# A change to a kernel

A Trainium2 kernel in raw Bass. Each change is traced through the code before it is run; then its result is given, and at the end why.

## The inputs

From the reference program:

~~~python
kernel_name = 'mk_adj_preln_d2_adj_r2_e2e5a5'
~~~

The reference program's inputs, by name, type and shape:

~~~text
x: float32 [32, 256, 128]
adj: float32 [256, 256]
L0_gnn_W1: float32 [128, 128]
L0_gnn_b1: float32 [128]
L0_gnn_W2: float32 [128, 128]
L0_gnn_b2: float32 [128]
L1_gnn_Wg0: float32 [128, 128]
L1_gnn_bg0: float32 [128]
L1_gnn_Wg1: float32 [128, 128]
L1_gnn_bg1: float32 [128]
L1_gnn_Wih: float32 [4, 512, 128]
L1_gnn_Whh: float32 [4, 512, 128]
L1_gnn_bih: float32 [4, 512]
L1_gnn_bhh: float32 [4, 512]
~~~

## The kernel

This version passes the check below. Parts that the changes do not touch are left out, as marked.

~~~python
from contextlib import ExitStack
import concourse.bass as bass
from concourse import mybir
F32 = mybir.dt.float32
BF16 = mybir.dt.bfloat16
ALU = mybir.AluOpType
ACT = mybir.ActivationFunctionType
AX = mybir.AxisListType
P = 128
TINY = 1e-30
E2_MIN = 1e-20
SEED = 1e-15
BIG = 1e15
MINOR_MIN = 1e-25
EPS = 1e-5
N_SKIP = 4
GATE = {"i": 0, "f": 1, "g": 2, "o": 3}
def gnn_kernel(nc, x, adj, W1, b1, W2, b2, Wg0, bg0, Wg1, bg1, Wih, Whh, bih, bhh, out):
    BATCH, N, D = x.shape
    NB = N // P
    K = N - 1
    WIDE_STEPS = P - 1
    CH = 16
    STEPS = N // 2
    ROWS = P // 2
    LANES = N // ROWS
    NCH = STEPS // CH
    WIDTH = (64, 128, 64)
    PTS = max(WIDTH)
    FINE = PTS // LANES
    SPAN = 4.0
    SWEEPS = len(WIDTH)
    CUTS = N // 16 - 1
    PAIRS = BATCH // 2
    GROUPS = BATCH // 4
    SLOTS = 4
    PHASE = {p: [(p, t, None) for t in range(p)] for p in range(2, N_SKIP + 1)}
    PHASE[1] = [(1, 0, 0), (1, 0, 1)]
    SETS = PAIRS // SLOTS
    UNITS = []
    for r in range(SETS + 1):
        for p in range(1, N_SKIP + 1):
            gr = r if p <= 2 else r - 1
            if 0 <= gr < SETS:
                UNITS += [(gr, un, q) for un in PHASE[p] for q in range(SLOTS)]
    NU = len(UNITS)
    W3 = N // 3
    SIX = ((W3 + 1) // 2, W3 // 2)
    assert D == P and NB == 2
    with ExitStack() as ctx:
        def sb(name, shape, dt=F32):
            return ctx.enter_context(nc.sbuf_tensor(name, shape, dt))
        def sem(name):
            return ctx.enter_context(nc.semaphore(name))
        bank = [ctx.enter_context(nc.psum_tensor(f"bank{i}", [P, 512], F32)) for i in range(8)]
        ident = sb("ident", [P, NB, N]); below = sb("below", [P, NB, N]); ones = sb("ones", [P, P])
# ... lines 57 to 61 left out
        X = sb("X", [P, NB, BATCH, D])
        H = sb("H", [P, NB, BATCH, D])
        O = sb("O", [P, NB, BATCH, D])
        W1s = sb("W1s", [P, D]); W2s = sb("W2s", [P, D]); Wg0s = sb("Wg0s", [P, D]); Wg1s = sb("Wg1s", [P, D])
        bias_col = sb("bias_col", [P, 2])
        bias_row = sb("bias_row", [1, 2, D])
        gate_in = sb("gate_in", [P, 2, N_SKIP, 4]); gate_b = sb("gate_b", [P, N_SKIP, 4])
        Wl = sb("Wl", [P, 2, N_SKIP, 4, D])
        WlT = sb("WlT", [P, 2, N_SKIP, 4, D])
        adj_sb = sb("adj_sb", [P, NB, N]); adjT = sb("adjT", [P, NB, N])
        rowsum_T = sb("rowsum_T", [1, N])
        stats = sb("stats", [P, NB, BATCH, 6]); mv = sb("mv", [P, NB, BATCH, 2]); rstd = sb("rstd", [P, NB, BATCH])
        stats2 = sb("stats2", [P, NB, BATCH, 6]); mv2 = sb("mv2", [P, NB, BATCH, 2]); rstd2 = sb("rstd2", [P, NB, BATCH])
        A = sb("A", [P, NB, N]); V = sb("V", [P, NB, N]); tmp = sb("tmp", [P, NB, N])
        deg = sb("deg", [P, 2]); rs = sb("rs", [P, 2]); dg = sb("dg", [P, 2]); dinv = sb("dinv", [P, 2]); pos = sb("pos", [P, 2])
        drow = sb("drow", [P, N]); sq = sb("sq", [P, 2])
        root = sb("root", [P, 1]); half = sb("half", [P, 1]);
        NG = sb("NG", [P, N, 2]); RC = sb("RC", [P, N, 2]); sh = sb("sh", [P, N])
        junk2 = sb("junk2", [P, 2, N])
        y = sb("y", [P, 2]); ym = sb("ym", [P, 2]); tm = sb("tm", [P, 2]); pc = sb("pc", [P, 2]); ncp = sb("ncp", [P, 2])
        xm = sb("xm", [P, 2]); cx = sb("cx", [P, 2]); zc = sb("zc", [P, 2]); sy = sb("sy", [P, 2]); yb = sb("yb", [P, 2]); vt = sb("vt", [P, 2])
# ... lines 83 to 85 left out
        RT = sb("RT", [P, NB, N]); MT = sb("MT", [P, NB, N]); Rm = sb("Rm", [P, NB, N])
# ... lines 87 to 95 left out
        R = o_rows[:, 18:22].rearrange("p r n -> p (r n)").rearrange("p (b k j) -> p b k j", b=NB, j=2)
# ... lines 97 to 105 left out
        SEGS = 4 * (N // CH)
# ... lines 107 to 120 left out
        w_rows = Wl[:].rearrange("p i k g d -> p (i k g d)").rearrange("p (r n) -> p r n", n=512)
        aggs, hid = w_rows[:, 0:2], w_rows[:, 2:4]
        b2bc = sb("b2bc", [P, D]); bg0m = sb("bg0m", [P, NB, D]); bg1m = sb("bg1m", [P, N])
        bg1row = sb("bg1row", [1, D])
        third = Wl[:].rearrange("p i k g d -> p (i k g d)")[:, 0:2 * 3 * 2 * SLOTS * W3].rearrange("p (e t a w) -> p e t a w", e=2, t=3, a=2 * SLOTS)
        HT = O[:].rearrange("p b a d -> p (b a d)").rearrange("p (a n) -> p a n", n=N)
        h_rows = H[:].rearrange("p b a d -> p (b a d)").rearrange("p (r n) -> p r n", n=N)
        gates = h_rows[:, 0:4 * SLOTS].rearrange("p (q g) n -> p q g n", g=4)
        cell, hst, ig, tc = (h_rows[:, (4 + i) * SLOTS:(5 + i) * SLOTS] for i in range(4))
        S = {n: sem(n) for n in """x_in adj_in w_in b_in lw_in consts dve_link colsum deg_rdy root0 diag_rdy drow_rdy lap_rdy
            lt_rdy adjT_rdy adjT_cp wlt_ps wlt_cp biases
            x_ready xrow_ready sig_ready root_ready g1_ready y_part y01_ready y0_ready y1_ready half_ready pb_ready p_ready c_ready
            xm_ready ym_ready vt_ready v_ready kc_ready ncp_ready sy_ready yb_ready t_ready s_ready prow_ready cx_ready gq_ready w_ready z_ready upd0 upd1 s_hist d0_ready seed_rdy half_upd
            ln_stats ln_root ln_rstd ln_norm
            wy_act wy_pool wy_pe poly_half sgn_ready chg_ready sweep_ps sweep_used ends_in ends_ps down_cp loc_in loc_ps sgn_carry
            z_norm z_root z_signed zt_ps zt_cp u_ps u_cp
            hT_ps hT_cp hw_ps hw_cp l0_agg l0_hids l1_y_ps l1_z_ps l0_o l0_os l0_y l0_x ln2_stats ln2_root ln2_norm ln2_relu
            l1_agg l1_aggs l1_y l1_ys l1_agg2 l1_agg2s l1_z l1_zs bgm_ps
            third_rdy gate_ps gate_act cell_rdy tanh_rdy h_rdy ig_rdy tr_ps out_add out_dma""".split()}
        block = ctx.enter_context(nc.Block())
        def halves(t):
            return t.rearrange("p (b n) -> p b n", b=NB)
        def window(c, p, t, part):
            if part is not None:
                return HT[:, 2 * c + part:2 * c + part + 1, :]
            if p == 2:
                return HT[:, 2 * c:2 * c + 2, t * P:(t + 1) * P]
            if p == 3:
                q = c % SLOTS
                return third[:, c // SLOTS % 2, t, 2 * q:2 * q + 2, :]
            o = (t % 2) * P
            return HT[:, 2 * c:2 * c + 2, o + t // 2:o + P:2]
        def sixth(rows, t, s):
            r, i = (3 * s + t) % 2, (3 * s + t) // 2
            return HT[:, rows, r * P + i:r * P + i + 3 * (SIX[s] - 1) + 1:3]
        def gate_at(p, q, i):
            n = 256 if p == 1 else 2 * (N // p)
            if p == 4:
                return bank[2 * q][:, n * i:n * (i + 1)]
            return bank[2 * q + i // 2][:, 256 * (i % 2):256 * (i % 2) + n]
        @block.sync
        def _(sp):
            sp.dma_start(adj_sb[:], adj.rearrange("(b p) n -> p b n", p=P)).then_inc(S["adj_in"], 16)
            xv = x.rearrange("a (p b) d -> p b a d", b=NB)
            for b in range(NB):
                sp.dma_start(X[:, b], xv[:, b]).then_inc(S["x_in"], 16)
            for t, w in ((W1s, W1), (W2s, W2), (Wg0s, Wg0), (Wg1s, Wg1)):
                sp.dma_start(t[:], w).then_inc(S["w_in"], 16)
# ... lines 169 to 185 left out
        def _(pool):
            g = nc.gpsimd
            for t, val in ((ident, 0.0), (ones, 1.0), (below, 1.0)):
                g.memset(t[:], val).then_inc(S["consts"], 1)
            pool.wait_ge(S["consts"], 3)
            g.affine_select(out=ident[:], in_=ident[:], compare_op=ALU.not_equal, fill=1.0, base=0,
                            pattern=[[P, NB], [-1, N]], channel_multiplier=1).then_inc(S["consts"], 1)
            g.affine_select(out=below[:], in_=below[:], compare_op=ALU.is_gt, fill=0.0, base=0,
                            pattern=[[P, NB], [-1, N]], channel_multiplier=1).then_inc(S["consts"], 1)
            for t, val in ((NG, 0.0), (RC, -1.0), (V, 0.0), (sgn, 1.0)):
                g.memset(t[:], val).then_inc(S["consts"], 1)
            g.iota(fine[:], pattern=[[1, FINE]], base=0, channel_multiplier=0, allow_small_or_imprecise_dtypes=True).then_inc(S["consts"], 1)
            g.iota(tau_row[:], pattern=[[2 * ROWS, LANES], [0, 2], [2, ROWS]], base=1 - N, channel_multiplier=0, allow_small_or_imprecise_dtypes=True).then_inc(S["consts"], 1)
            for i, o in enumerate((0, ROWS)):
                pool.wait_ge(S["consts"], 11 + 2 * i)
                g.iota(grid[o:o + ROWS], pattern=[[1, WIDTH[0]]], base=0, channel_multiplier=WIDTH[0], allow_small_or_imprecise_dtypes=True).then_inc(S["consts"], 1)
                pool.wait_ge(S["consts"], 12 + 2 * i)
                g.iota(tau_col[o:o + ROWS], pattern=[[2 * ROWS, LANES]], base=1 - N, channel_multiplier=2, allow_small_or_imprecise_dtypes=True).then_inc(S["consts"], 1)
            pool.wait_ge(S["consts"], 15)
            for o in range(2):
                for i in range(2):
                    g.tensor_copy(sel[:, o, i], ident[:, 0, o * ROWS:(o + 1) * ROWS]).then_inc(S["consts"], 1)
            pool.wait_ge(S["consts"], 19)
            g.tensor_tensor(fold[:], sel[:, 0], sel[:, 1], ALU.add).then_inc(S["consts"], 1)
            g.tensor_copy(R[:, :, 0:K, 1], ident[:, :, 1:N]).then_inc(S["consts"], 1)
            for k in range(K):
                c0 = k + 1
                b0 = 0 if k < P - 1 else 1
                w = 2 - b0
                pb = NG[:, k, 0:1]
                x, bs = R[:, b0:2, k, 0], slice(b0, 2)
                last = k + 1 == K
                pool.wait_ge(S["x_ready"], k + 1)
                if not last:
                    g.tensor_tensor(xm[:, bs], x, below[:, bs, c0], ALU.mult).then_inc(S["xm_ready"], 1)
                    pool.wait_ge(S["y1_ready"], k + 1)
# ... lines 222 to 230 left out
                    g.tensor_tensor(tm[:, bs], yb[:, bs], RC[:, k, 0:1].to_broadcast([P, w]), ALU.mult).then_inc(S["t_ready"], 1)
                    g.tensor_tensor(kc[:], pb, RC[:, k, 1:2], ALU.mult).then_inc(S["kc_ready"], 1)
                else:
                    pool.wait_ge(S["pb_ready"], k + 1)
                if k:
                    pool.wait_ge(S["v_ready"], k)
                g.tensor_tensor(vt[:, bs], ident[:, bs, c0], pb.to_broadcast([P, w]), ALU.mult).then_inc(S["vt_ready"], 1)
                pool.wait_ge(S["vt_ready"], k + 1)
                g.tensor_tensor(V[:, bs, k], x, vt[:, bs], ALU.subtract).then_inc(S["v_ready"], 1)
            def wy(i):
                act, me = S["wy_act"], S["wy_pool"]
                if i == 0:
                    pool.wait_ge(act, 1)
                    pool.wait_ge(S["v_ready"], K)
                    for b in range(NB):
                        ins = g.tensor_tensor(Vh[:, b], V[:, b], sc[:], ALU.mult)
                    ins.then_inc(me, 1)
                elif i == 1:
                    pool.wait_ge(act, 2)
                    g.affine_select(out=Pm[:], in_=Gs[:], compare_op=ALU.is_gt, fill=0.0, base=0,
                                    pattern=[[-P, NB], [1, N]], channel_multiplier=-1).then_inc(me, 1)
                elif i == 2:
                    pool.wait_ge(act, 4)
                    g.tensor_tensor(RT[:], ident[:], PmT[:], ALU.subtract).then_inc(me, 1)
                    g.tensor_tensor(MT[:], ident[:], PmT[:], ALU.add).then_inc(me, 1)
                elif i < 17 and i % 2 == 1:
                    r = (i - 3) // 2
                    pool.wait_ge(act, 5 + 3 * r)
                    g.tensor_tensor(IP[:], ident[:], Pm[:], ALU.add).then_inc(me, 1)
                elif i == 18:
                    pool.wait_ge(act, 27)
                    g.tensor_tensor(Yn[:], Yn[:], ident[:], ALU.add).then_inc(me, 1)
                    pool.wait_ge(me, 12)
                    g.tensor_tensor(Yn[:], Yn[:], ident[:], ALU.add).then_inc(me, 1)
                elif i == 21:
                    pool.wait_ge(act, 30)
                    g.tensor_tensor(QTp[:].rearrange("p b (r i) -> p b i r", r=2), QT[:].rearrange("p b (i r) -> p b i r", r=2),
                                    ident[:].rearrange("p b (i r) -> p b i r", r=2), ALU.add).then_inc(me, 1)
# ... lines 269 to 280 left out
        @block.scalar
        def _(act):
            a = nc.scalar.activation
            act.wait_ge(S["adjT_rdy"], 1)
            for j in range(NB):
                a(adjT[:, j].rearrange("p (r b i) -> p b i r", r=2, b=NB), bank[6][:, j * N:(j + 1) * N].rearrange("p (b i r) -> p b i r", b=NB, r=2),
                  ACT.Copy).then_inc(S["adjT_cp"], 1)
            act.wait_ge(S["deg_rdy"], 1)
            a(sq[:], deg[:], ACT.Sqrt).then_inc(S["root0"], 1)
            for k in range(K):
                c0 = k + 1
                bs = slice(0 if k < P - 1 else 1, 2)
                last = k + 1 == K
                act.wait_ge(S["sig_ready"], k + 1)
                a(root[:], bank[0][:, 0:1], ACT.Sqrt, scale=4.0).then_inc(S["root_ready"], 1)
                if not last:
                    act.wait_ge(S["p_ready"], k + 1)
                    act.wait_ge(S["c_ready"], k + 1)
                    a(ncp[:, bs], pc[:, bs], ACT.Identity, scale=RC[:, k, 1:2]).then_inc(S["ncp_ready"], 1)
                act.wait_ge(S["s_ready" if last else "gq_ready"], k + 1)
                a(sh[:, k:k + 1], bank[7 if k % 2 == 0 else 1][:, 0:1], ACT.Copy).then_inc(S["s_hist"], 1)
                if k == P + 64:
                    act.wait_ge(S["ln_stats"], 1)
                    a(rstd[:], mv[:, :, :, 1], ACT.Sqrt).then_inc(S["ln_root"], 1)
            act.wait_ge(S["c_ready"], K)
            a(sc[:], RC[:, :, 1], ACT.Sqrt, scale=-1.0).then_inc(S["wy_act"], 1)
            def evac(dst, src, scale=1.0):
                a(dst[:], halves(bank[src][:]), ACT.Copy, scale=scale).then_inc(S["wy_act"], 1)
            def wy(i):
                if 1 <= i <= 21:
                    act.wait_ge(S["wy_pe"], i)
                if i == 1:
                    evac(Gs, 1); evac(VT, 2)
                elif i == 2:
                    evac(PmT, 1)
                elif 3 <= i <= 16:
                    if i % 2 == 1:
                        act.wait_ge(S["wy_pool"], 4 + (i - 3) // 2)
                        evac(Pm, 1); evac(PmT, 2)
                    else:
                        evac(RT, 3)
                elif i == 17:
                    evac(Rm, 1)
                elif i == 18:
                    evac(Yn, 2, -1.0)
                elif i == 19:
                    evac(RT, 1)
                elif i == 20:
                    evac(RVT, 2)
                elif i == 21:
                    evac(QT, 1, -1.0)
            for s in range(SWEEPS):
                w = WIDTH[s]
                for c in range(NCH):
# ... lines 335 to 348 left out
                    if 22 <= u < 24:
                        for q in range(4):
                            act.wait_ge(S["wlt_ps"], 4 * (u - 22) + q + 1)
                            a(WlT[:, u - 22, q], bank[4 + q % 2][:].rearrange("p (g d) -> p g d", g=4), ACT.Copy).then_inc(S["wlt_cp"], 1)
                act.wait_ge(S["ends_ps"], s + 1)
                a(down[:, :, 0:w], bank[6][:, 0:2 * w].rearrange("p (i w) -> p i w", w=w), ACT.Copy).then_inc(S["down_cp"], 1)
            for c in range(PAIRS + 1):
                if c < PAIRS:
                    act.wait_ge(S["hT_ps"], c + 1)
                    if c >= 2:
                        act.wait_ge(S["hw_ps"], c - 1)
                    a(aggs[:, c % 2], bank[2 + c % 2][:], ACT.Relu).then_inc(S["hT_cp"], 1)
                if c >= 1:
                    e = c - 1
                    act.wait_ge(S["hw_ps"], e + 1)
                    a(H[:, :, 2 * e:2 * e + 2].rearrange("p b a d -> p a b d"), bank[4 + e % 2][:].rearrange("p (a b d) -> p a b d", a=2, b=NB),
                      ACT.Copy).then_inc(S["hw_cp"], 1)
            act.wait_ge(S["z_norm"], 1)
            a(zn[:], ssq[:], ACT.Sqrt).then_inc(S["z_root"], 1)
            act.wait_ge(S["zt_ps"], 1)
            a(Zk[:], halves(bank[1][:]), ACT.Copy).then_inc(S["zt_cp"], 1)
            act.wait_ge(S["u_ps"], 1)
            a(U[:], halves(bank[2][:]), ACT.Copy).then_inc(S["u_cp"], 1)
            act.wait_ge(S["u_ps"], 2)
            a(UT[:], halves(bank[3][:]), ACT.Copy).then_inc(S["u_cp"], 1)
            for c in range(PAIRS + 5):
                if c < PAIRS:
                    act.wait_ge(S["l0_agg"], c + 1)
                    if c >= 2:
                        act.wait_ge(S["l0_o"], c - 1)
                    a(hid[:, c % 2], bank[c % 2][:], ACT.Relu, bias=bias_col[:, 0:1]).then_inc(S["l0_hids"], 1)
                if c >= 4 and c % 2 == 0 and (c - 4) // 2 < GROUPS:
                    gr = (c - 4) // 2
                    act.wait_ge(S["ln2_stats"], gr + 1)
                    a(rstd2[:, :, 4 * gr:4 * gr + 4], mv2[:, :, 4 * gr:4 * gr + 4, 1], ACT.Sqrt).then_inc(S["ln2_root"], 1)
                if c >= 6 and c % 2 == 0:
                    gr = (c - 6) // 2
                    for e in (2 * gr, 2 * gr + 1):
                        act.wait_ge(S["ln2_norm"], e + 1)
                        a(H[:, :, 2 * e:2 * e + 2], H[:, :, 2 * e:2 * e + 2], ACT.Relu).then_inc(S["ln2_relu"], 1)
            for c in range(PAIRS):
                act.wait_ge(S["l1_agg"], c + 1)
                a(aggs[:, c % 2], bank[c % 2][:], ACT.Copy).then_inc(S["l1_aggs"], 1)
                act.wait_ge(S["l1_ys"], c + 1)
                a(H[:, :, 2 * c:2 * c + 2], H[:, :, 2 * c:2 * c + 2], ACT.Relu).then_inc(S["l1_y"], 1)
            for c in range(PAIRS):
                act.wait_ge(S["l1_agg2"], c + 1)
                a(aggs[:, c % 2], bank[4 + c % 2][:], ACT.Copy).then_inc(S["l1_agg2s"], 1)
                act.wait_ge(S["l1_zs"], c + 1)
                v = HT[:, 2 * c:2 * c + 2]
                a(v, v, ACT.Relu).then_inc(S["l1_z"], 1)
            for u in range(NU + 1):
                if u < NU:
# ... lines 402 to 418 left out
        def _(pe):
            mm = nc.tensor.matmul
            idf = ident[:, 0, 0:P]
            def mm256(dst, L, R):
                for m in range(NB):
                    for b in range(NB):
                        last = mm(bank[dst][:, m * N:(m + 1) * N], L[:, b, m * P:(m + 1) * P], R[:, b, :], start=(b == 0), stop=(b == 1))
                return last
            def tr256(dst, src):
                for b in range(NB):
                    for j in range(NB):
                        last = nc.tensor.transpose(bank[dst][:, j * N + b * P:j * N + (b + 1) * P], src[:, b, j * P:(j + 1) * P], idf)
                return last
            pe.wait_ge(S["adj_in"], 16)
            pe.wait_ge(S["consts"], 5)
            for b in range(NB):
                for j in range(NB):
# ... lines 436 to 439 left out
                    last = mm(bank[0][:, j:j + 1], adj_sb[:, b, j * P:(j + 1) * P], ones[:, 0:1], start=(b == 0), stop=(b == 1))
            last.then_inc(S["colsum"], 1)
            pe.wait_ge(S["diag_rdy"], 1)
            for b in range(NB):
                last = mm(bank[1][:, 0:N], ones[:], tmp[:, b, :], start=(b == 0), stop=(b == 1))
            last.then_inc(S["drow_rdy"], 1)
            pe.wait_ge(S["lap_rdy"], 1)
            tr256(2, A).then_inc(S["lt_rdy"], 1)
            pe.wait_ge(S["half_upd"], 1)
            pe.wait_ge(S["consts"], 21)
            mm(bank[2][:, 0:1], ident[:, 0, 0:1].to_broadcast([P, P]), A[:, 0, 0:1], start=True, stop=True).then_inc(S["d0_ready"], 1)
            for k in range(K):
                c0 = k + 1
                bl = (0, 1) if k < P - 1 else (1,)
                last = k + 1 == K
                xb, sb_ = bank[4 - k % 2], bank[7 if k % 2 == 0 else 1]
                pe.wait_ge(S["x_ready"], k + 1)
                for b in bl:
                    ins = nc.tensor.transpose(xb[:, b * P:(b + 1) * P], R[:, b, k, 0:1].to_broadcast([P, P]), idf)
# ... lines 459 to 474 left out
                if not last:
# ... lines 476 to 478 left out
                    ins.then_inc(S["prow_ready"], 1)
            def wy(i):
                act, pool, me = S["wy_act"], S["wy_pool"], S["wy_pe"]
                if i == 1:
                    pe.wait_ge(pool, 1)
                    mm256(1, Vh, Vh)
                    tr256(2, Vh).then_inc(me, 1)
                elif i == 2:
                    pe.wait_ge(act, 3)
                    pe.wait_ge(pool, 2)
                    tr256(1, Pm).then_inc(me, 1)
                elif i <= 16:
                    r = (i - 3) // 2
                    if i % 2 == 1:
                        pe.wait_ge(act, 4 + 3 * r)
                        mm256(1, PmT, Pm)
                        mm256(2, Pm, PmT).then_inc(me, 1)
                    else:
                        pe.wait_ge(act, 6 + 3 * r)
                        pe.wait_ge(pool, 5 + r)
                        mm256(3, IP, RT).then_inc(me, 1)
                elif i == 17:
                    pe.wait_ge(act, 25)
                    tr256(1, RT).then_inc(me, 1)
                elif i == 18:
                    pe.wait_ge(act, 26)
                    mm256(2, MT, Rm).then_inc(me, 1)
                elif i == 19:
                    pe.wait_ge(pool, 13)
                    mm256(1, Yn, RT).then_inc(me, 1)
                elif i == 20:
                    pe.wait_ge(act, 28)
                    mm256(2, RT, VT).then_inc(me, 1)
                elif i == 21:
                    pe.wait_ge(act, 29)
                    mm256(1, RVT, VT).then_inc(me, 1)
            for s in range(SWEEPS):
# ... lines 516 to 542 left out
                if s == 0:
# ... lines 544 to 547 left out
                    last.then_inc(S["loc_ps"], 1)
            pe.wait_ge(S["ln_norm"], NB * BATCH)
            pe.wait_ge(S["wy_act"], 30)
            pe.wait_ge(S["wlt_cp"], 8)
            pe.wait_ge(S["w_in"], 64)
            for c in range(PAIRS + 1):
                if c < PAIRS:
                    if c >= 2:
                        pe.wait_ge(S["hT_cp"], c - 1)
                    for j in range(4):
                        last = nc.tensor.transpose(bank[2 + c % 2][:, j * P:(j + 1) * P], H[:, j % 2, 2 * c + j // 2, :], idf)
                    last.then_inc(S["hT_ps"], 1)
                if c >= 1:
                    e = c - 1
                    pe.wait_ge(S["hT_cp"], e + 1)
                    if e >= 2:
                        pe.wait_ge(S["hw_cp"], e - 1)
# ... lines 565 to 587 left out
            mm256(3, Zk, QTp).then_inc(S["u_ps"], 1)
            def aggregate(dst, c, M):
                for a_ in range(2):
                    for b in range(NB):
                        last = mm(bank[dst][:, a_ * N:(a_ + 1) * N], H[:, b, 2 * c + a_, :], M[:, b, :], start=(b == 0), stop=(b == 1))
                return last
# ... lines 594 to 633 left out
            for c in range(PAIRS + 1):
# ... lines 635 to 639 left out
                if c >= 1:
                    e = c - 1
                    pe.wait_ge(S["l1_agg2s"], e + 1)
                    if e >= 2:
                        pe.wait_ge(S["l1_zs"], e - 1)
                    mm(bank[6 + e % 2][:], Wg1s[:], aggs[:, e % 2], start=True, stop=True).then_inc(S["l1_z_ps"], 1)
            def give_back(c, dst):
                for a_ in range(2):
                    for b in range(NB):
                        last = nc.tensor.transpose(bank[dst][:, (b * 2 + a_) * P:(b * 2 + a_ + 1) * P], HT[:, 2 * c + a_, b * P:(b + 1) * P], idf)
                last.then_inc(S["tr_ps"], 1)
# ... lines 651 to 680 left out
        def _(dve):
            v = nc.vector
            n_link = [0]
            def link(ins):
                n_link[0] += 1
                ins.then_inc(S["dve_link"], 1)
                dve.wait_ge(S["dve_link"], n_link[0])
            def mark(ins):
                n_link[0] += 1
                return ins.then_inc(S["dve_link"], 1)
            tt, ts, stt = v.tensor_tensor, v.tensor_scalar, v.scalar_tensor_tensor
            dve.wait_ge(S["adj_in"], 16)
            dve.wait_ge(S["consts"], 5)
            link(v.tensor_reduce(rs[:], adj_sb[:], AX.X, ALU.add))
            link(tt(tmp[:], adj_sb[:], ident[:], ALU.mult))
            link(v.tensor_reduce(dg[:], tmp[:], AX.X, ALU.add))
            link(tt(rs[:], rs[:], dg[:], ALU.subtract))
            dve.wait_ge(S["colsum"], 1)
            link(tt(deg[:], rs[:], bank[0][:, 0:2], ALU.add))
# ... lines 700 to 702 left out
            dve.wait_ge(S["root0"], 1)
            link(v.reciprocal(dinv[:], sq[:]))
            link(tt(dinv[:], dinv[:], pos[:], ALU.mult))
            for b in range(NB):
# ... lines 707 to 710 left out
            ts(tmp[:], ident[:], SEED, None, ALU.mult).then_inc(S["seed_rdy"], 1)
            for b in range(NB):
                link(stt(out=A[:, b], in0=ident[:, b], scalar=rs[:, b:b + 1], in1=adj_sb[:, b], op0=ALU.mult, op1=ALU.subtract))
                ins = stt(out=A[:, b], in0=A[:, b], scalar=dinv[:, b:b + 1], in1=drow[:], op0=ALU.mult, op1=ALU.mult)
            ins.then_inc(S["lap_rdy"], 1)
            dve.wait_ge(S["lt_rdy"], 1)
            link(tt(A[:], A[:], halves(bank[2][:]), ALU.add))
            ts(A[:], A[:], 0.5, None, ALU.mult).then_inc(S["half_upd"], 1)
            dve.wait_ge(S["half_upd"], 1)
            dve.wait_ge(S["consts"], 21)
            NORM_AT = P
            def norm1(k, h):
                n = 2 * (k - NORM_AT) + h
                b, i = divmod(n % (NB * BATCH), BATCH)
                if n < 0:
                    return
                if n == 0:
                    dve.wait_ge(S["x_in"], 32)
                if n < 64:
                    v.bn_stats(stats[:, b, i, :], X[:, b, i, :])
                elif n < 128:
                    ins = v.bn_aggr(mv[:, b, i, :], stats[:, b, i, :])
                    if n == 127:
                        link(ins)
                        ts(mv[:, :, :, 1], mv[:, :, :, 1], EPS, None, ALU.add).then_inc(S["ln_stats"], 1)
                elif n == 134:
                    dve.wait_ge(S["ln_root"], 1)
                    v.reciprocal(stats[:, :, :, 0], rstd[:]).then_inc(S["ln_rstd"], 1)
                elif 140 <= n < 204:
                    b, i = divmod(n - 140, BATCH)
                    if n == 140:
                        dve.wait_ge(S["ln_rstd"], 1)
                    ts(H[:, b, i], X[:, b, i], mv[:, b, i, 0:1], stats[:, b, i, 0:1], ALU.subtract, ALU.mult).then_inc(S["ln_norm"], 1)
            link(tt(R[:, :, 0, 0], A[:, :, 0], below[:, :, 0], ALU.mult))
            dve.wait_ge(S["seed_rdy"], 1)
            tt(R[:, :, 0, 0], R[:, :, 0, 0], tmp[:, :, 1], ALU.add).then_inc(S["x_ready"], 1)
            for k in range(K):
                c0 = k + 1
                b0 = 0 if k < P - 1 else 1
                bl, bs, w = range(b0, 2), slice(b0, 2), 2 - b0
                last = k + 1 == K
                xb, sb_ = bank[4 - k % 2], bank[7 if k % 2 == 0 else 1]
                x0, s_, y0_ = xb[:, c0:c0 + 1], sb_[:, 0:1], sb_[:, 1:2]
                sigma = bank[0][:, 0:1]
                pb, prn, nc_ = NG[:, k, 0:1], RC[:, k, 0:1], RC[:, k, 1:2]
                dve.wait_ge(S["xrow_ready"], k + 1)
                ts(half[:], x0, 0.0, 0.5, ALU.is_lt, ALU.subtract).then_inc(S["half_ready"], 1)
                for b in reversed(bl):
                    e = P if b == 0 else N
                    if k:
                        dve.wait_ge(S["upd1" if b else "upd0"], k)
                    v.tensor_tensor_reduce(out=junk2[:, b, c0:e], in0=A[:, b, c0:e], in1=xb[:, c0:e], scale=1.0, scalar=0.0,
                                           op0=ALU.mult, op1=ALU.add, accum_out=y[:, b:b + 1]).then_inc(S["y1_ready" if b else "y_part"], 1)
                norm1(k, 0)
                dve.wait_ge(S["half_ready"], k + 1)
                dve.wait_ge(S["root_ready"], k + 1)
                tt(pb, root[:], half[:], ALU.mult).then_inc(S["pb_ready"], 1)
                if b0 == 0:
                    dve.wait_ge(S["pb_ready"], k + 1)
                    stt(out=NG[:, k, 1:2], in0=pb, scalar=x0, in1=sigma, op0=ALU.mult, op1=ALU.subtract).then_inc(S["g1_ready"], 1)
                    dve.wait_ge(S["y01_ready"], k + 1)
                    stt(out=y[:, 0:1], in0=bank[6][:, 0:1], scalar=below[:, 0, k:k + 1], in1=y[:, 0:1], op0=ALU.mult, op1=ALU.add).then_inc(S["y0_ready"], 1)
                    dve.wait_ge(S["y0_ready"], k + 1)
                    stt(out=pc[:, bs], in0=A[:, bs, c0], scalar=pb, in1=y[:, bs], op0=ALU.mult, op1=ALU.subtract, reverse1=True).then_inc(S["p_ready"], 1)
                else:
                    dve.wait_ge(S["pb_ready"], k + 1)
                    if not last:
                        stt(out=pc[:, bs], in0=A[:, bs, c0], scalar=pb, in1=y[:, bs], op0=ALU.mult, op1=ALU.subtract, reverse1=True).then_inc(S["p_ready"], 1)
                    stt(out=NG[:, k, 1:2], in0=pb, scalar=x0, in1=sigma, op0=ALU.mult, op1=ALU.subtract).then_inc(S["g1_ready"], 1)
                    dve.wait_ge(S["g1_ready"], k + 1)
                v.reciprocal(RC[:, k, :], NG[:, k, :]).then_inc(S["c_ready"], 1)
                if last:
                    break
                dve.wait_ge(S["xm_ready"], k + 1)
                dve.wait_ge(S["c_ready"], k + 1)
                tt(cx[:, bs], xm[:, bs], nc_.to_broadcast([P, w]), ALU.mult).then_inc(S["cx_ready"], 1)
                dve.wait_ge(S["s_ready"], k + 1)
                stt(out=gqn[:], in0=prn, scalar=s_, in1=y0_, op0=ALU.mult, op1=ALU.subtract, reverse1=True).then_inc(S["gq_ready"], 1)
                dve.wait_ge(S["t_ready"], k + 1)
                dve.wait_ge(S["gq_ready"], k + 1)
                stt(out=R[:, bs, k + 1, 0], in0=cx[:, bs], scalar=gqn[:], in1=tm[:, bs], op0=ALU.mult, op1=ALU.subtract, reverse1=True).then_inc(S["x_ready"], 1)
                norm1(k, 1)
                todo = [b for b in reversed(bl) if c0 + 1 < (P if b == 0 else N)]
                dve.wait_ge(S["kc_ready"], k + 1)
                dve.wait_ge(S["prow_ready"], k + 1)
                stt(out=wk[:], in0=bank[5][:, c0:c0 + 1], scalar=gqn[:], in1=kc[:], op0=ALU.add, op1=ALU.mult).then_inc(S["w_ready"], 1)
                for b in todo:
                    e = P if b == 0 else N
                    stt(out=A[:, b, c0 + 1:e], in0=bank[5][:, c0 + 1:e], scalar=cx[:, b:b + 1], in1=A[:, b, c0 + 1:e], op0=ALU.mult, op1=ALU.add)
                dve.wait_ge(S["ncp_ready"], k + 1)
                dve.wait_ge(S["w_ready"], k + 1)
                stt(out=zc[:, bs], in0=cx[:, bs], scalar=wk[:], in1=ncp[:, bs], op0=ALU.mult, op1=ALU.subtract, reverse1=True).then_inc(S["z_ready"], 1)
                dve.wait_ge(S["z_ready"], k + 1)
                for b in todo:
# ... lines 805 to 838 left out
            link(ts(e2mid[:], ne2[:, STEPS:STEPS + 1], bnd[:, 7:8], bnd[:, 7:8], ALU.mult, ALU.mult))
            def changes(n, w):
                dve.wait_ge(S["sgn_ready"], n + 1)
                if n % 2 == 0 and n:
                    dve.wait_ge(S["sgn_carry"], n // 2)
                if n >= 2:
                    dve.wait_ge(S["sweep_ps"], n - 1)
                o = 8 * (n % 2)
                tt(chg[:, o:o + 8, 0:w], sgn[:, o + 1:o + 9, 0:w], sgn[:, o:o + 8, 0:w], ALU.mult).then_inc(S["chg_ready"], 1)
            for s in range(SWEEPS):
# ... lines 849 to 907 left out
                if s == 0:
# ... lines 909 to 911 left out
                    link(ts(ind0, tau, shift_sum[:, 0:1], None, ALU.is_gt))
                    tt(ind0, ind0, ind1, ALU.subtract).then_inc(S["loc_in"], 1)
                    dve.wait_ge(S["loc_ps"], 1)
                    for j in range(LANES):
# ... lines 916 to 943 left out
            dseg, nseg = (m.rearrange("p q (c i) -> p (q c) i", i=CH) for m in (dl4, nn4))
            def wide(m, i):
                return m[:, :, i:i + 1].to_broadcast([P, SEGS, 2])
            tt(term1[:, 0], wide(nseg, 0), uv[:, :, :, 0], ALU.mult)
# ... lines 948 to 1061 left out
            ins.then_inc(S["z_signed"], 1)
            def norm2(gr):
                dve.wait_ge(S["ln2_root"], gr + 1)
                link(v.reciprocal(stats2[:, :, 4 * gr:4 * gr + 4, 0], rstd2[:, :, 4 * gr:4 * gr + 4]))
                for i in range(4 * gr, 4 * gr + 4):
                    for b in range(NB):
                        ins = ts(H[:, b, i], X[:, b, i], mv2[:, b, i, 0:1], stats2[:, b, i, 0:1], ALU.subtract, ALU.mult)
                    if i % 2:
                        ins.then_inc(S["ln2_norm"], 1)
            for c in range(1, PAIRS + 2):
# ... lines 1072 to 1076 left out
                if c >= 3 and c % 2:
# ... lines 1078 to 1092 left out
                    link(ins)
                    ts(mv2[:, :, 4 * gr:4 * gr + 4, 1], mv2[:, :, 4 * gr:4 * gr + 4, 1], EPS, None, ALU.add).then_inc(S["ln2_stats"], 1)
            norm2(GROUPS - 1)
            for e in range(PAIRS):
# ... lines 1097 to 1099 left out
            for e in range(PAIRS):
                dve.wait_ge(S["l1_z_ps"], e + 1)
                tt(HT[:, 2 * e:2 * e + 2, :], bank[6 + e % 2][:].rearrange("p (a n) -> p a n", a=2),
                   bg1m[:].unsqueeze(1).to_broadcast([P, 2, N]), ALU.add).then_inc(S["l1_zs"], 1)
            def hidden(w):
                gr, (p, t, part), q = UNITS[w]
                n = 256 if p == 1 else 2 * (N // p)
# ... lines 1107 to 1119 left out
                else:
                    tt(hst[:, q, 0:n], og, th, ALU.mult).then_inc(S["h_rdy"], 1)
            def residual(c, src):
                dve.wait_ge(S["tr_ps"], c + 1)
                xs = X[:, :, 2 * c:2 * c + 2, :]
                tt(xs, xs, bank[src][:].rearrange("p (b a d) -> p b a d", a=2, b=NB), ALU.add).then_inc(S["out_add"], 1)
# ... lines 1126 to 1146 left out
_INS = ['x', 'adj', 'L0_gnn_W1', 'L0_gnn_b1', 'L0_gnn_W2', 'L0_gnn_b2', 'L1_gnn_Wg0', 'L1_gnn_bg0', 'L1_gnn_Wg1', 'L1_gnn_bg1',
        'L1_gnn_Wih', 'L1_gnn_Whh', 'L1_gnn_bih', 'L1_gnn_bhh']
def kernel(**inputs):
# ... lines 1150 to 1154 left out
    for name in _INS:
        a = np.ascontiguousarray(inputs[name])
        arrays[f"in_{name}"] = a
        args.append(nc.dram_tensor(f"in_{name}", a.shape, mybir.dt.from_np(a.dtype), kind="ExternalInput").ap())
    args.append(nc.dram_tensor("out_0", inputs["x"].shape, F32, kind="ExternalOutput").ap())
# ... lines 1160 to 1163 left out
~~~

## The check

Each version is built for the chip and then run in the instruction-level simulator with its race detector on. The run must end, and the outputs must be finite and agree with the reference within bounds. A version can fail by a data race, a semaphore race, a deadlock, NaN or inf, wrong values, a read of memory that it has not written, or a refusal by the build. The simulator fills memory that was never written with NaN and refuses most reads of bytes that still belong to an earlier tile.

## Change 1, to the kernel above

~~~diff
--- before.py
+++ after.py
@@ -44,6 +44,7 @@
             if 0 <= gr < SETS:
                 UNITS += [(gr, un, q) for un in PHASE[p] for q in range(SLOTS)]
     NU = len(UNITS)
+    SUM_AT = (4, 70, 72, 138, 142)
     W3 = N // 3
     SIX = ((W3 + 1) // 2, W3 // 2)
     assert D == P and NB == 2
@@ -70,7 +71,8 @@
         WlT = sb("WlT", [P, 2, N_SKIP, 4, D])
         adj_sb = sb("adj_sb", [P, NB, N]); adjT = sb("adjT", [P, NB, N])
         rowsum_T = sb("rowsum_T", [1, N])
-        stats = sb("stats", [P, NB, BATCH, 6]); mv = sb("mv", [P, NB, BATCH, 2]); rstd = sb("rstd", [P, NB, BATCH])
+        tot = sb("tot", [P, NB, BATCH]); nmean = sb("nmean", [P, NB, BATCH]); rstd = sb("rstd", [P, NB, BATCH])
+        shift = sb("shift", [P, NB, BATCH]); eps_col = sb("eps_col", [P, 1]); xjunk = sb("xjunk", [P, D])
         stats2 = sb("stats2", [P, NB, BATCH, 6]); mv2 = sb("mv2", [P, NB, BATCH, 2]); rstd2 = sb("rstd2", [P, NB, BATCH])
         A = sb("A", [P, NB, N]); V = sb("V", [P, NB, N]); tmp = sb("tmp", [P, NB, N])
         deg = sb("deg", [P, 2]); rs = sb("rs", [P, 2]); dg = sb("dg", [P, 2]); dinv = sb("dinv", [P, 2]); pos = sb("pos", [P, 2])
@@ -131,7 +133,7 @@
             lt_rdy adjT_rdy adjT_cp wlt_ps wlt_cp biases
             x_ready xrow_ready sig_ready root_ready g1_ready y_part y01_ready y0_ready y1_ready half_ready pb_ready p_ready c_ready
             xm_ready ym_ready vt_ready v_ready kc_ready ncp_ready sy_ready yb_ready t_ready s_ready prow_ready cx_ready gq_ready w_ready z_ready upd0 upd1 s_hist d0_ready seed_rdy half_upd
-            ln_stats ln_root ln_rstd ln_norm
+            ln_sum ln_mean ln_var ln_root ln_rstd ln_shift ln_norm
             wy_act wy_pool wy_pe poly_half sgn_ready chg_ready sweep_ps sweep_used ends_in ends_ps down_cp loc_in loc_ps sgn_carry
             z_norm z_root z_signed zt_ps zt_cp u_ps u_cp
             hT_ps hT_cp hw_ps hw_cp l0_agg l0_hids l1_y_ps l1_z_ps l0_o l0_os l0_y l0_x ln2_stats ln2_root ln2_norm ln2_relu
@@ -194,18 +196,19 @@
                             pattern=[[P, NB], [-1, N]], channel_multiplier=1).then_inc(S["consts"], 1)
             for t, val in ((NG, 0.0), (RC, -1.0), (V, 0.0), (sgn, 1.0)):
                 g.memset(t[:], val).then_inc(S["consts"], 1)
+            g.memset(eps_col[:], EPS).then_inc(S["consts"], 1)
             g.iota(fine[:], pattern=[[1, FINE]], base=0, channel_multiplier=0, allow_small_or_imprecise_dtypes=True).then_inc(S["consts"], 1)
             g.iota(tau_row[:], pattern=[[2 * ROWS, LANES], [0, 2], [2, ROWS]], base=1 - N, channel_multiplier=0, allow_small_or_imprecise_dtypes=True).then_inc(S["consts"], 1)
             for i, o in enumerate((0, ROWS)):
-                pool.wait_ge(S["consts"], 11 + 2 * i)
+                pool.wait_ge(S["consts"], 12 + 2 * i)
                 g.iota(grid[o:o + ROWS], pattern=[[1, WIDTH[0]]], base=0, channel_multiplier=WIDTH[0], allow_small_or_imprecise_dtypes=True).then_inc(S["consts"], 1)
-                pool.wait_ge(S["consts"], 12 + 2 * i)
+                pool.wait_ge(S["consts"], 13 + 2 * i)
                 g.iota(tau_col[o:o + ROWS], pattern=[[2 * ROWS, LANES]], base=1 - N, channel_multiplier=2, allow_small_or_imprecise_dtypes=True).then_inc(S["consts"], 1)
-            pool.wait_ge(S["consts"], 15)
+            pool.wait_ge(S["consts"], 16)
             for o in range(2):
                 for i in range(2):
                     g.tensor_copy(sel[:, o, i], ident[:, 0, o * ROWS:(o + 1) * ROWS]).then_inc(S["consts"], 1)
-            pool.wait_ge(S["consts"], 19)
+            pool.wait_ge(S["consts"], 20)
             g.tensor_tensor(fold[:], sel[:, 0], sel[:, 1], ALU.add).then_inc(S["consts"], 1)
             g.tensor_copy(R[:, :, 0:K, 1], ident[:, :, 1:N]).then_inc(S["consts"], 1)
             for k in range(K):
@@ -237,6 +240,9 @@
                 g.tensor_tensor(vt[:, bs], ident[:, bs, c0], pb.to_broadcast([P, w]), ALU.mult).then_inc(S["vt_ready"], 1)
                 pool.wait_ge(S["vt_ready"], k + 1)
                 g.tensor_tensor(V[:, bs, k], x, vt[:, bs], ALU.subtract).then_inc(S["v_ready"], 1)
+                if k == SUM_AT[3]:
+                    pool.wait_ge(S["ln_rstd"], 1)
+                    g.tensor_tensor(shift[:], nmean[:], rstd[:], ALU.mult).then_inc(S["ln_shift"], 1)
             def wy(i):
                 act, me = S["wy_act"], S["wy_pool"]
                 if i == 0:
@@ -287,6 +293,30 @@
                   ACT.Copy).then_inc(S["adjT_cp"], 1)
             act.wait_ge(S["deg_rdy"], 1)
             a(sq[:], deg[:], ACT.Sqrt).then_inc(S["root0"], 1)
+            def norm1(k):
+                for first, what in zip(SUM_AT, ("sum", "mean", "var", "root", "norm")):
+                    n = k - first
+                    if not 0 <= n < (NB * BATCH if what in ("sum", "var", "norm") else 1):
+                        continue
+                    b, i = divmod(n, BATCH)
+                    if what == "sum":
+                        if n == 0:
+                            act.wait_ge(S["x_in"], 32)
+                        a(xjunk[:], X[:, b, i], ACT.Copy, accum_out=tot[:, b, i:i + 1]).then_inc(S["ln_sum"], 1)
+                    elif what == "mean":
+                        act.wait_ge(S["ln_sum"], NB * BATCH)
+                        a(nmean[:], tot[:], ACT.Copy, scale=-1.0 / D).then_inc(S["ln_mean"], 1)
+                    elif what == "var":
+                        if n == 0:
+                            act.wait_ge(S["ln_mean"], 1)
+                        a(xjunk[:], X[:, b, i], ACT.Square, bias=nmean[:, b, i:i + 1], accum_out=tot[:, b, i:i + 1]).then_inc(S["ln_var"], 1)
+                    elif what == "root":
+                        act.wait_ge(S["ln_var"], NB * BATCH)
+                        a(rstd[:], tot[:], ACT.Sqrt, scale=1.0 / D, bias=eps_col[:]).then_inc(S["ln_root"], 1)
+                    else:
+                        if n == 0:
+                            act.wait_ge(S["ln_shift"], 1)
+                        a(H[:, b, i], X[:, b, i], ACT.Relu, scale=rstd[:, b, i:i + 1], bias=shift[:, b, i:i + 1]).then_inc(S["ln_norm"], 1)
             for k in range(K):
                 c0 = k + 1
                 bs = slice(0 if k < P - 1 else 1, 2)
@@ -299,9 +329,7 @@
                     a(ncp[:, bs], pc[:, bs], ACT.Identity, scale=RC[:, k, 1:2]).then_inc(S["ncp_ready"], 1)
                 act.wait_ge(S["s_ready" if last else "gq_ready"], k + 1)
                 a(sh[:, k:k + 1], bank[7 if k % 2 == 0 else 1][:, 0:1], ACT.Copy).then_inc(S["s_hist"], 1)
-                if k == P + 64:
-                    act.wait_ge(S["ln_stats"], 1)
-                    a(rstd[:], mv[:, :, :, 1], ACT.Sqrt).then_inc(S["ln_root"], 1)
+                norm1(k)
             act.wait_ge(S["c_ready"], K)
             a(sc[:], RC[:, :, 1], ACT.Sqrt, scale=-1.0).then_inc(S["wy_act"], 1)
             def evac(dst, src, scale=1.0):
@@ -357,7 +385,7 @@
                     act.wait_ge(S["hT_ps"], c + 1)
                     if c >= 2:
                         act.wait_ge(S["hw_ps"], c - 1)
-                    a(aggs[:, c % 2], bank[2 + c % 2][:], ACT.Relu).then_inc(S["hT_cp"], 1)
+                    a(aggs[:, c % 2], bank[2 + c % 2][:], ACT.Copy).then_inc(S["hT_cp"], 1)
                 if c >= 1:
                     e = c - 1
                     act.wait_ge(S["hw_ps"], e + 1)
@@ -446,7 +474,7 @@
             pe.wait_ge(S["lap_rdy"], 1)
             tr256(2, A).then_inc(S["lt_rdy"], 1)
             pe.wait_ge(S["half_upd"], 1)
-            pe.wait_ge(S["consts"], 21)
+            pe.wait_ge(S["consts"], 22)
             mm(bank[2][:, 0:1], ident[:, 0, 0:1].to_broadcast([P, P]), A[:, 0, 0:1], start=True, stop=True).then_inc(S["d0_ready"], 1)
             for k in range(K):
                 c0 = k + 1
@@ -717,30 +745,7 @@
             link(tt(A[:], A[:], halves(bank[2][:]), ALU.add))
             ts(A[:], A[:], 0.5, None, ALU.mult).then_inc(S["half_upd"], 1)
             dve.wait_ge(S["half_upd"], 1)
-            dve.wait_ge(S["consts"], 21)
-            NORM_AT = P
-            def norm1(k, h):
-                n = 2 * (k - NORM_AT) + h
-                b, i = divmod(n % (NB * BATCH), BATCH)
-                if n < 0:
-                    return
-                if n == 0:
-                    dve.wait_ge(S["x_in"], 32)
-                if n < 64:
-                    v.bn_stats(stats[:, b, i, :], X[:, b, i, :])
-                elif n < 128:
-                    ins = v.bn_aggr(mv[:, b, i, :], stats[:, b, i, :])
-                    if n == 127:
-                        link(ins)
-                        ts(mv[:, :, :, 1], mv[:, :, :, 1], EPS, None, ALU.add).then_inc(S["ln_stats"], 1)
-                elif n == 134:
-                    dve.wait_ge(S["ln_root"], 1)
-                    v.reciprocal(stats[:, :, :, 0], rstd[:]).then_inc(S["ln_rstd"], 1)
-                elif 140 <= n < 204:
-                    b, i = divmod(n - 140, BATCH)
-                    if n == 140:
-                        dve.wait_ge(S["ln_rstd"], 1)
-                    ts(H[:, b, i], X[:, b, i], mv[:, b, i, 0:1], stats[:, b, i, 0:1], ALU.subtract, ALU.mult).then_inc(S["ln_norm"], 1)
+            dve.wait_ge(S["consts"], 22)
             link(tt(R[:, :, 0, 0], A[:, :, 0], below[:, :, 0], ALU.mult))
             dve.wait_ge(S["seed_rdy"], 1)
             tt(R[:, :, 0, 0], R[:, :, 0, 0], tmp[:, :, 1], ALU.add).then_inc(S["x_ready"], 1)
@@ -761,7 +766,9 @@
                         dve.wait_ge(S["upd1" if b else "upd0"], k)
                     v.tensor_tensor_reduce(out=junk2[:, b, c0:e], in0=A[:, b, c0:e], in1=xb[:, c0:e], scale=1.0, scalar=0.0,
                                            op0=ALU.mult, op1=ALU.add, accum_out=y[:, b:b + 1]).then_inc(S["y1_ready" if b else "y_part"], 1)
-                norm1(k, 0)
+                if k == SUM_AT[3]:
+                    dve.wait_ge(S["ln_root"], 1)
+                    v.reciprocal(rstd[:], rstd[:]).then_inc(S["ln_rstd"], 1)
                 dve.wait_ge(S["half_ready"], k + 1)
                 dve.wait_ge(S["root_ready"], k + 1)
                 tt(pb, root[:], half[:], ALU.mult).then_inc(S["pb_ready"], 1)
@@ -789,7 +796,6 @@
                 dve.wait_ge(S["t_ready"], k + 1)
                 dve.wait_ge(S["gq_ready"], k + 1)
                 stt(out=R[:, bs, k + 1, 0], in0=cx[:, bs], scalar=gqn[:], in1=tm[:, bs], op0=ALU.mult, op1=ALU.subtract, reverse1=True).then_inc(S["x_ready"], 1)
-                norm1(k, 1)
                 todo = [b for b in reversed(bl) if c0 + 1 < (P if b == 0 else N)]
                 dve.wait_ge(S["kc_ready"], k + 1)
                 dve.wait_ge(S["prow_ready"], k + 1)
~~~

### Trace

1. The hunks, in order.
 - `SUM_AT = (4, 70, 72, 138, 142)` is a new Python tuple.
 - Buffers `stats`, `mv` go. `tot`, `nmean`, `shift`, `eps_col`, `xjunk` arrive, and `rstd` stays.
 - Semaphores: `ln_stats` goes. `ln_sum`, `ln_mean`, `ln_var`, `ln_shift` arrive.
 - Pool gets a memset of `eps_col`, and `consts` thresholds 11/12/15/19 become 12/13/16/20.
 - Pool at k == 138 computes `shift` after `ln_rstd`.
 - ScalarE gets a `norm1(k)` with five stages, called at the end of each k trip. The old `k == P + 64` root goes.
 - The hT evacuation changes from Relu to Copy, since Relu now sits in the normalisation.
 - PE and VectorE `consts` waits change from 21 to 22.
 - VectorE loses its `norm1` and both calls, and gains a wait on `ln_root` plus a reciprocal at k == `SUM_AT[3]`.

2. Space and semaphores. Removed per partition: 2*32*6*4 = 1536 bytes and 512 bytes. Added: 3*256 + 4 + 512 = 1284 bytes. SBUF shrinks. The semaphore list grows by three names.

3. `consts` by hand. Three memsets give 3, two selects give 5, four memsets give 9, `eps_col` gives 10, `fine` and `tau_row` give 12. The i=0 wait of 12 is met, `grid` gives 13, wait 13, `tau_col` gives 14. For i=1: wait 14, 15, wait 15, 16. Wait 16, four copies give 20, wait 20, `fold` and `R` give 22. Every threshold matches `pe.wait_ge(S["consts"], 22)` and the VectorE one.

4. The sum stage. NB*BATCH is 64 (the old code used `n < 64` for the same range, so BATCH is 32). n = k - 4, so k = 4 handles (b,i) = (0,0), k = 36 handles (1,0), and k = 67 handles (1,31). `act.wait_ge(S["x_in"], 32)` covers both X DMAs, each adding 16. `tot[:, b, i:i+1]` is written before `nmean` reads it: at k = 70 `act.wait_ge(S["ln_sum"], NB * BATCH)` asks for 64, reached by the k = 67 op. Closed.

5. Does `xjunk` race with itself? It is written at k = 4, 5, and so on by one engine, with no wait on `ln_sum` in between. Nothing reads it. ScalarE is strict FIFO, so a later completion on its queue covers the earlier write. After the k = 4 write, the k = 5 `root` op completes behind it, VectorE's `pb_ready` and `p_ready` follow from `root_ready`, and ScalarE waits `p_ready` 6 before the next `xjunk` write at the end of trip 5. So the next write sits behind a semaphore chain that passes through a later completion on the same queue. No fault is seen.

6. Mean and variance. At k = 70 `nmean = -tot/D`. At k = 72 the first variance op waits `ln_mean` 1, then Square with bias `nmean` column sums (x-mean)^2 into `tot`; the overwrite of `tot` comes after the mean has read it. k = 72..135 gives 64 ops. Square with a [P,1] bias is a legal ACTIVATE form, and the accumulator output is part of the instruction.

7. The root stage. For k = 138, `first` is 138, n = 0, the `what` is "root". It waits `ln_var` 64, met by the k = 135 op, and issues Sqrt with scale 1/D and bias `eps_col`, adding `ln_root` 1. `eps_col` was memset on Pool before `consts` 22; VectorE begins its k loop after that wait, and ScalarE at k = 138 is behind VectorE's signals. Values are var + EPS under the root. Good.

8. Now where does this stand relative to its consumer? On VectorE, in trip k: `if k == SUM_AT[3]: dve.wait_ge(S["ln_root"], 1)`. The test is k == 138, the same trip. Its place is after the `tensor_tensor_reduce` and before `dve.wait_ge(S["half_ready"], k + 1)`, `pb_ready`, `p_ready`, `c_ready` and `gq_ready`.

9. What must ScalarE pass before it issues the root in trip 138? In order: `act.wait_ge(S["sig_ready"], 139)`, the `root[:]` op, then, as K = 255 and 138 is not last, `act.wait_ge(S["p_ready"], 139)`, `act.wait_ge(S["c_ready"], 139)`, the `ncp` op, `act.wait_ge(S["gq_ready"], 139)`, the `sh` copy, and only then `norm1(k)`.

10. Who gives `p_ready` its 139th increment? Each VectorE trip k but the last adds one. Trips 0..137 give 138. Trip 138 is past P-1 = 127, so the `else` branch applies: `dve.wait_ge(S["pb_ready"], k + 1)`, then the `pc` op with `then_inc(S["p_ready"], 1)`. That lies after the `ln_root` wait on the same in-order queue. `pb_ready` 139 is after it too. The printed lines name no other `p_ready` incrementer, and the wait counts k + 1 match one per trip.

11. Could an earlier trip have raised `ln_root`? The `for first, what` loop gives "root" a range of 1, so only n = 0 passes the `continue`. k = 137 gives n = -1 and is skipped. The old ScalarE line at `k == P + 64`, which also incremented `ln_root`, is deleted. So `ln_root` is 0 when VectorE arrives in trip 138. VectorE waits for ScalarE's root, and ScalarE waits for VectorE's `p_ready` 139. The cycle is closed on every schedule.

12. The old spacing for contrast: `ln_stats` came at n = 127, VectorE trip 191. ScalarE took it at the end of trip 192, and VectorE waited for `ln_root` at n = 134, trip 195. There the consumer was three trips behind the producer. The new code has none.

13. Remaining places. Pool at 138 waits `ln_rstd`, after its `v_ready` op. It would hang as well, only as a consequence. ScalarE's Relu at k = 142..205 waits `ln_shift`, and PE waits `ln_norm` 64: the counts fit. rstd*x + (-mean*rstd), then Relu, equals the old relu after normalisation, and Copy in the hT evacuation keeps it. In-place `v.reciprocal(rstd[:], rstd[:])` has equal element positions.

14. Weighing: no earlier certain fault appears in trips 0..137. The stop in trip 138 is unconditional: VectorE at `ln_root` >= 1, ScalarE at `p_ready` >= 139. The forecast is that the run stops in a deadlock before any output is written.

Verdict before the run: it deadlocks (chance of passing: 2 in 100).

### Result

The version deadlocked.

~~~text
DeadlockException: Deadlock detected!
simulate(): machine quiescent with 16 timeline(s) still parked — deadlock:
  Core 0: DVE waits for ACT, ACT waits for DVE.
  Core 0: DVE is stuck at I-18560 (Reciprocal, kernel.py:771): ln_root (Sem156) is 0 and must be >= 1. ACT I-5520 (Activation, kernel.py:315) would add 1, but comes 3 instructions after I-5515, where ACT is stuck.
  Core 0: ACT is stuck at I-5515 (EventSemaphore, just before kernel.py:329): p_ready (Sem130) is 138 and must be >= 139. DVE I-18565 (TensorScalarPtr, kernel.py:785) would add 1, but comes 3 instructions after I-18560, where DVE is stuck; 115 more instructions would add to it.
  Core 0: SP is stuck at I-69 (DMACopy, kernel.py:185): out_add (Sem214) is 0 and must be >= 1. DVE I-25289 (TensorTensor, kernel.py:1131) would add 1, but comes 4094 instructions after I-18560, where DVE is stuck; 15 more instructions woul
~~~

## Trying a fix

Steps 8 to 11 found this: DVE holds at `ln_root` 0 of 1, ACT at `p_ready` 138 of 139, each owing the other's increment in trip 138. A repair must move the reciprocal one trip behind the root, and Pool's `shift`, which waits for it, too.

~~~diff
--- before.py
+++ after.py
@@ -241,5 +241,5 @@
                 pool.wait_ge(S["vt_ready"], k + 1)
                 g.tensor_tensor(V[:, bs, k], x, vt[:, bs], ALU.subtract).then_inc(S["v_ready"], 1)
-                if k == SUM_AT[3]:
+                if k == SUM_AT[3] + 1:
                     pool.wait_ge(S["ln_rstd"], 1)
                     g.tensor_tensor(shift[:], nmean[:], rstd[:], ALU.mult).then_inc(S["ln_shift"], 1)
@@ -767,5 +767,5 @@
                     v.tensor_tensor_reduce(out=junk2[:, b, c0:e], in0=A[:, b, c0:e], in1=xb[:, c0:e], scale=1.0, scalar=0.0,
                                            op0=ALU.mult, op1=ALU.add, accum_out=y[:, b:b + 1]).then_inc(S["y1_ready" if b else "y_part"], 1)
-                if k == SUM_AT[3]:
+                if k == SUM_AT[3] + 1:
                     dve.wait_ge(S["ln_root"], 1)
                     v.reciprocal(rstd[:], rstd[:]).then_inc(S["ln_rstd"], 1)
~~~

In trip 138 VectorE now gives `p_ready`, `c_ready` and `gq_ready` 139, so ScalarE reaches the root without anything from trip 139. The reciprocal follows early in trip 139 and `shift` at the end of Pool's trip 139, before ScalarE needs `ln_shift` in trip 142. No count or buffer changes. The remaining risk is a fault hidden after trip 138, such as an early write of `H` over an alias in left-out lines or a value error; nothing printed points to one. Chance of passing: 90 in 100.

The patched version passed the check.

The pass confirms that the hang is gone and that nothing hidden behind it fails the check; the patched version was not run on a chip. It cures the fault and keeps the whole change. "A repair must move the reciprocal one trip behind the root" is too strong: a reciprocal placed in trip 138, after the `gq_ready` increment, would also break the cycle. The printed lines do not require the Pool hunk either: at the end of its trip 138, Pool's wait for `ln_rstd` holds back only its trip 139, and no printed line on the way to the reciprocal needs that trip. This rests on the printed lines alone, and no run tested the patch without the Pool hunk.

## Why change 1 failed

The rule comes from the code: an engine's wait holds back every increment printed after it, so a wait deadlocks when its only producer stands behind a wait on one of those increments. The earlier kernel was protected by distance, with the root three trips ahead of the reciprocal.

The Trainium skill's PSUM page states that ScalarE and VectorE queues are strict FIFO, so a chip would hang too (not run).

The trace in hindsight. The forecast was right, and steps 8 to 11 decided it.

Step 10 leaned on the printed lines naming every `p_ready` source, with some lines left out. The message bears it out: it places the next increment on VectorE, and its count of 115 more equals that engine's trips 139 to 253.

The patched version settles step 3's thresholds, the accumulation and the Relu move as far as the check goes. Step 13's remark on Pool is not settled, since the message shown does not list Pool and part of its trip is left out.

To carry over. When work is moved between engines inside a loop where they already hand off every trip, write out both engines' order within the one trip: a consumer placed before a per-trip increment must not wait for a producer issued after the wait on that same trip's increment.
